# A change to a kernel

A Trainium2 kernel in raw Bass. Each change is traced through the code before it is run; then its result is given, and at the end why.

## The inputs

From the reference program:

~~~python
kernel_name = 'mk_hybrid_d2_jaxref_r8_eb51c3'
~~~

The reference program's inputs, by name, type and shape:

~~~text
L0_attn_a_x: float32 [4, 1024, 128]
L0_attn_a_Wq: float32 [128, 128]
L0_attn_a_Wk: float32 [128, 128]
L0_attn_a_Wv: float32 [128, 128]
L0_attn_b_Wq: float32 [128, 128]
L0_attn_b_Wk: float32 [128, 128]
L0_attn_b_Wv: float32 [128, 128]
L0_attn_b_Wff: float32 [128, 128]
L0_attn_b_bff: float32 [128]
L0_ffn_router_prob: float32 [4, 256, 4]
L0_ffn_norm_w: float32 [128]
L0_ffn_norm_b: float32 [128]
L0_ffn_q_w: float32 [128, 128]
L0_ffn_q_b: float32 [128]
L0_ffn_k_w: float32 [128, 128]
L0_ffn_k_b: float32 [128]
L0_ffn_v_w: float32 [128, 128]
L0_ffn_v_b: float32 [128]
L0_ffn_o_w: float32 [128, 128]
L0_ffn_o_b: float32 [128]
L1_attn_a_Wq: float32 [128, 1024]
L1_attn_a_bq: float32 [1024]
L1_attn_a_Wk: float32 [128, 1024]
L1_attn_a_bk: float32 [1024]
L1_attn_a_Wv: float32 [128, 1024]
L1_attn_a_bv: float32 [1024]
L1_attn_a_Wproj: float32 [1024, 128]
L1_attn_a_bproj: float32 [128]
L1_attn_a_wq_feat: float32 [64, 32]
L1_attn_a_wk_feat: float32 [64, 32]
L1_attn_b_Wq: float32 [128, 128]
L1_attn_b_Wk: float32 [128, 128]
L1_attn_b_Wv: float32 [128, 128]
L1_attn_b_Wg1: float32 [128, 16]
L1_attn_b_Wg2: float32 [16, 128]
L1_attn_b_bg2: float32 [128]
L1_attn_b_Wg: float32 [128, 128]
L1_attn_b_g_norm_w: float32 [8]
L1_attn_b_Wo: float32 [128, 128]
L1_ffn_router_ln_scale: float32 [128]
L1_ffn_router_ln_bias: float32 [128]
L1_ffn_router_w: float32 [8, 128]
L1_ffn_router_b: float32 [8]
L1_ffn_expert_ln_scale: float32 [8, 128]
L1_ffn_expert_ln_bias: float32 [8, 128]
L1_ffn_w1: float32 [8, 512, 128]
L1_ffn_b1: float32 [8, 512]
L1_ffn_w2: float32 [8, 128, 512]
L1_ffn_b2: float32 [8, 128]
~~~

## The kernel

This version passes the check below. Parts that the changes do not touch are left out, as marked.

~~~python
from contextlib import ExitStack
import concourse.bass as bass
from concourse import mybir
F32 = mybir.dt.float32
F32R = mybir.dt.float32r
BF16 = mybir.dt.bfloat16
ALU = mybir.AluOpType
ACT = mybir.ActivationFunctionType
AX = mybir.AxisListType.X
P = 128
D = 128
B = 4
T = 1024
TILES = T // P
NT = B * TILES
BANK = 512
MASKED = -1.0e30
LN_EPS = 1e-5
class Core:
    def __init__(self, nc, ctx):
        self.nc, self.ctx = nc, ctx
        self.x = ctx.enter_context(nc.sbuf_tensor("x_resident", [P, NT, D], F32))
# ... lines 23 to 28 stand in the diff
        self.x_in = [nc.alloc_semaphore(name=f"x_in{b}") for b in range(B)]
        self.passed = nc.alloc_semaphore(name="passed")
        self.stage = ""
    def sem(self, name):
        return self.nc.alloc_semaphore(name=f"{self.stage}_{name}")
    def sbuf(self, stage_ctx, name, shape, dtype=F32):
        return stage_ctx.enter_context(self.nc.sbuf_tensor(f"{self.stage}_{name}", shape, dtype))
def wait_past(engine, semaphore, value):
    if not (isinstance(value, int) and value <= 0):
        engine.wait_ge(semaphore, value)
def wait_apart(core, engine, semaphore, value):
    engine.wait_ge(semaphore, value)
# ... lines 41 to 46 left out
def load_stage(core, x_dram):
    nc = core.nc
    core.stage = "load"
    filled, shaped = core.sem("filled"), core.sem("shaped")
    with nc.Block() as block:
        @block.sync
        def _(sp):
            load_sequence(core, sp, x_dram, 0)
        @block.gpsimd
        def _(pool):
            pool.memset(core.ident[:], 0.0).then_inc(filled, 1)
            pool.wait_ge(filled, 1)
            pool.affine_select(out=core.ident[:], in_=core.ident[:], compare_op=ALU.not_equal, fill=1.0,
# ... lines 60 to 67 stand in the diff
            pool.wait_ge(shaped, 4)
            pool.tensor_copy(core.ident_bf[:], core.ident[:]).then_inc(shaped, 1)
            pool.wait_ge(shaped, 5)
class LayerNorm:
    STEPS = 2 * TILES
    def __init__(self, core, ctx, name="ln"):
        self.core = core
# ... lines 75 to 82 left out
        before = it * self.STEPS
# ... lines 84 to 88 left out
    def rstd_of(self, pool, it):
        wait_apart(self.core, pool, self.steps, (it + 1) * self.STEPS)
        pool.tensor_scalar(self.padded[:], self.moments[:, :, 1], LN_EPS, None, ALU.add).then_inc(self.padded_ready, 1)
        pool.wait_ge(self.padded_ready, it + 1)
        pool.tensor_tensor(self.rstd[:], self.padded[:], self.core.minus_half[:, 0:TILES], ALU.pow).then_inc(self.scaled, 1)
def causal_stage(core, x_dram, wq_t, wk_t, wv_t):
    nc, x, bank = core.nc, core.x, core.bank
    core.stage = "causal"
    scale = float(D) ** -0.5
    s_ = core.sem
    w_in, mask_made = s_("w_in"), s_("mask_made")
# ... lines 100 to 105 left out
    groups = [(qt, g) for qt in range(TILES) for g in range(qt // 4 + 1)]
    NG = len(groups)
    with ExitStack() as ctx:
        sb = lambda name, shape, dtype=F32: core.sbuf(ctx, name, shape, dtype)
# ... lines 110 to 115 left out
        top, shift, total, inverse = (sb("top", [P, TILES]), sb("shift", [P, TILES]), sb("total", [P, TILES]),
                                      sb("inverse", [P, TILES]))
# ... lines 118 to 120 left out
            def _(sp):
                sp.dma_start(wq[:], wq_t).then_inc(w_in, 16)
                sp.dma_start(wk[:], wk_t).then_inc(w_in, 16)
                sp.dma_start(wv[:], wv_t).then_inc(w_in, 16)
                for b in range(1, B):
                    load_sequence(core, sp, x_dram, b)
            @block.gpsimd
            def _(pool):
                pool.memset(above[:], 0.0).then_inc(mask_made, 1)
                pool.wait_ge(mask_made, 1)
                pool.affine_select(out=above[:], in_=above[:], compare_op=ALU.is_ge, fill=MASKED, base=0,
                                   pattern=[[-1, P]], channel_multiplier=1).then_inc(mask_made, 1)
                with pool.Fori(0, B) as it:
                    ln.rstd_of(pool, it)
# ... lines 135 to 196 left out
            def _(act):
                with act.Fori(0, B) as it:
                    for c in range(chunks):
                        act.wait_ge(turned, it * chunks + (c + 1))
                        act.activation(h_t[:, c * BANK:(c + 1) * BANK], bank[:, c, :], ACT.Copy).then_inc(ht_copied, 1)
                    for c in range(chunks):
                        act.wait_ge(projected, it * 6 + (1 + c))
                        act.activation(q_t[:, c * BANK:(c + 1) * BANK], bank[:, 2 + c, :],
                                       ACT.Copy).then_inc(qkv_copied, 1)
                    act.wait_ge(projected, it * 6 + 5)
                    act.activation(v[:, 0:4, :].rearrange("p i d -> p (i d)"), bank[:, 6, :],
                                   ACT.Copy).then_inc(qkv_copied, 1)
                    for qt in range(TILES):
                        s = 2 * (qt % 2)
                        act.wait_ge(shifted, it * TILES + (qt + 1))
                        if qt >= 2:
                            act.wait_ge(p_turned, it * NG + (1 + max(n for n, (q, _) in enumerate(groups)
                                                                     if q == qt - 2)))
                        row = bank[:, s:s + 2, :].rearrange("p b n -> p (b n)")[:, 0:(qt + 1) * P]
                        act.activation(p[:, qt % 2, 0:(qt + 1) * P], row, ACT.Exp, bias=shift[:, qt:qt + 1],
                                       scale=scale, accum_out=total[:, qt:qt + 1]).then_inc(probs, 1)
# ... lines 218 to 278 left out
    GROUP = 4
# ... lines 280 to 282 left out
        self.core, self.name, self.heads, self.kind = core, name, heads, kind
        self.width = D // heads
        self.groups = heads // self.GROUP
# ... lines 286 to 288 left out
        self.rows = sum(self.pairs) * self.width
        self.span = min(n for n in (32, 64, 128) if n >= self.rows + 2)
        self.per_tile = min(2, P // self.span)
        self.slabs = self.GROUP // self.per_tile
        self.gw = self.GROUP * self.width
        shape = [self.total, self.slabs, self.per_tile, self.parts, self.width, T]
# ... lines 295 to 297 left out
        core.stage = name
# ... lines 299 to 301 left out
        self.k_stack = core.sbuf(ctx, "k_stack", [P, self.SLOTS, self.slabs, T], kind)
# ... lines 303 to 314 left out
        for part in range(self.parts):
# ... lines 316 to 335 left out
def project_stage(core, hd, w, masked):
    nc, x, bank = core.nc, core.x, core.bank
    core.stage = hd.name + "_p"
    s_ = core.sem
    w_in, counted, factored, both_made, grow_made = (
        s_("w_in"), s_("counted"), s_("factored"), s_("both_made"), s_("grow_made"))
    normed, grown, biased, pads_set, ones_set = (
        s_("normed"), s_("grown"), s_("biased"), s_("pads_set"), s_("ones_set"))
# ... lines 344 to 346 left out
    kept, widened = s_("kept"), s_("widened")
# ... lines 348 to 353 left out
    with ExitStack() as ctx:
        sb = lambda name, shape, dtype=F32: core.sbuf(ctx, name, shape, dtype)
# ... lines 356 to 370 left out
        with nc.Block() as block:
            @block.sync
            def _(sp):
                for tile, source in ((wq, w["q"]), (wk, w["k"]), (wv, w["v"])):
                    sp.dma_start(tile[:, 0, :], source).then_inc(w_in, 16)
                sp.dma_start(out_bias[:], w["out_bias"].partition_broadcast(P)).then_inc(w_in, 16)
                if masked:
                    sp.dma_start(v_bias[:], w["v_bias"].partition_broadcast(P)).then_inc(w_in, 16)
                    for tile, source in ((q_bias, "q_bias"), (k_bias, "k_bias"), (norm_w, "norm_w"),
                                         (norm_b, "norm_b")):
                        sp.dma_start(tile[:], w[source].rearrange("(d o) -> d o", o=1)).then_inc(w_in, 16)
                sp.dma_start(hd.wo[:, 0, :], w["o"]).then_inc(hd.wo_in, 16)
                def store(b):
                    for n in range(2):
                        sp.wait_ge(last_sem, (2 * b + n + 1) * LASTS)
                        hd.store(sp, b, n)
                store(0)
                store(1)
                sp.wait_ge(ones_set, hd.SLOTS)
                hd.load(sp, 0)
                for b in range(2, B - 1):
                    store(b)
# ... lines 393 to 431 left out
            def _(dve):
# ... lines 433 to 446 left out
                def cut_rest(b, n):
                    for c in range(chunks):
# ... lines 449 to 452 left out
                        if hd.parts == 2:
                            wait_past(dve, parts_out[b % 2], b // 2 * 32 * hd.parts)
                            dst = parts[n][:, b % 2, 1, cols(c)]
                        else:
                            wait_past(dve, last_cut, 2 * b + n - 1)
                            wait_past(dve, second_cut, 2 * b + n - 1)
                            dst = rest[:, n, cols(c)]
                        if masked:
                            bias = (q_bias, k_bias)[n]
                            dve.scalar_tensor_tensor(dst, whole, bias[:], high, ALU.add,
                                                     ALU.subtract).then_inc(rest_cut, 1)
                        else:
                            dve.tensor_tensor(dst, whole, high, ALU.subtract).then_inc(rest_cut, 1)
                def cut_last(b, n):
                    dve.wait_ge(second_cut, 2 * b + n + 1)
                    wait_past(dve, parts_out[b % 2], b // 2 * 32 * hd.parts)
                    dve.tensor_tensor(parts[n][:, b % 2, 2, :], rest[:, n, :], parts[n][:, b % 2, 1, :],
                                      ALU.subtract).then_inc(last_cut, 1)
                def store_values(b):
                    for c in range(2):
                        dve.wait_ge(projected, b * 6 + (5 + c))
                        for g in range(hd.groups):
                            dst = hd.values[:, b * hd.groups + g, 4 * c:4 * c + 4, :].rearrange(
# ... lines 476 to 478 left out
                            if masked:
                                vb = v_bias[:, g * hd.gw:(g + 1) * hd.gw].rearrange("p (j e) -> p j e", e=hd.width)
                                vb = vb.unsqueeze(1).broadcast_to([P, 4, hd.GROUP, hd.width])
                                dve.tensor_tensor(dst, src, vb, ALU.add).then_inc(v_copied, 1)
                            else:
                                dve.tensor_copy(dst, src).then_inc(v_copied, 1)
# ... lines 485 to 491 left out
                for b in range(B):
# ... lines 493 to 498 left out
                    store_values(b)
                    if hd.parts == 3:
# ... lines 501 to 509 stand in the diff
                        wait_past(act, projected, (b - 1) * 6)
                        dst = h_t[:, b % 2, cols(c)]
                        if masked:
                            act.activation(dst, bank[:, c, :], ACT.Identity, bias=norm_b[:],
                                           scale=norm_w[:]).then_inc(ht_copied, 1)
                        else:
                            act.activation(dst, bank[:, c, :], ACT.Copy).then_inc(ht_copied, 1)
                def grow_rows(b):
                    act.wait_ge(widened, (b + 1) * OTHERS)
                    act.wait_ge(normed, (b + 1) * TILES)
                    for i in range(TILES):
                        row = x[:, b * TILES + i, :]
                        act.activation(row, row, ACT.Identity, bias=fall[:, b, i:i + 1],
                                       scale=grow[:, b, i:i + 1]).then_inc(grown, 1)
                def cut_high(b, n):
                    wait_past(act, parts_out[b % 2], b // 2 * 32 * hd.parts)
                    for c in range(chunks):
                        act.wait_ge(projected, b * 6 + (2 * n + c + 1))
                        dst, src = parts[n][:, b % 2, 0, cols(c)], bank[:, 2 + 2 * n + c, :]
                        if masked:
                            act.activation(dst, src, ACT.Identity, bias=(q_bias, k_bias)[n][:]).then_inc(high_cut, 1)
                        else:
                            act.activation(dst, src, ACT.Copy).then_inc(high_cut, 1)
                def cut_second(b, n):
                    act.wait_ge(rest_cut, 4 * b + 2 * n + 2)
                    act.activation(parts[n][:, b % 2, 1, :], rest[:, n, :], ACT.Copy).then_inc(second_cut, 1)
# ... lines 536 to 548 stand in the diff
                        keep_rows(weight)
                copy_turned(0)
                if masked:
# ... lines 552 to 567 left out
            def _(pe):
# ... lines 569 to 575 left out
                def project(b):
                    pe.wait_ge(ht_copied, (b + 1) * chunks)
                    if masked and b == 0:
                        pe.wait_ge(kept, 6)
# ... lines 580 to 590 left out
                    for c in range(2):
                        wait_past(pe, v_copied, (2 * (b - 1) + c + 1) * hd.groups)
# ... lines 593 to 601 left out
def attend_stage(core, hd):
    nc, bank = core.nc, core.bank
    core.stage = hd.name + "_a"
    s_ = core.sem
    G, W, T2 = hd.GROUP, hd.width, T // 2
    scale = float(D) ** -0.5
    LOADS, SLOTS, qk_in = hd.LOADS, hd.SLOTS, hd.qk_in
    q_stack, k_stack = hd.q_stack, hd.k_stack
    scored, maxed, top_made, high_made, shifts_made = (
        s_("scored"), s_("maxed"), s_("top_made"), s_("high_made"), s_("shifts_made"))
    shift_turned, shift_copied, shift_in = s_("shift_turned"), s_("shift_copied"), s_("shift_in")
    shifted, probs, mixed, mix_copied, mix_turned, inverted, written = (
        s_("shifted"), s_("probs"), s_("mixed"), s_("mix_copied"), s_("mix_turned"), s_("inverted"), s_("written"))
    RING, ITEMS, PAIRS = 3, 32, 16
    ST, MIX = 4, 7
    UNITS = 2 * hd.total
# ... lines 618 to 624 left out
    def loaded(u):
        return (u // 2 // SLOTS + 1) * 16 * LOADS
# ... lines 627 to 633 stand in the diff
        inverse = sb("inverse", [P, 4, G])
        p = sb("p", [P, 4, G, T2])
        with nc.Block() as block:
            @block.sync
            def _(sp):
                def shift_load(u):
                    qc = u % 2
                    sp.wait_ge(shift_copied, u + 1)
                    for part in range(2):
                        for h in range(hd.per_tile):
                            row = h * hd.span + hd.rows + part
                            heads = slice(part * G + h, part * G + G, hd.per_tile)
                            sp.dma_start(hd.plain(q_stack[row:row + 1, slot(u), :, qc * T2:(qc + 1) * T2]),
                                         hd.plain(shift_rows[heads, qc, :])).then_inc(shift_in, 16)
                hd.load(sp, 1)
                for u in range(UNITS):
                    shift_load(u)
                    if u == 0:
                        for n in range(2):
                            hd.store(sp, B - 1, n)
                        hd.load(sp, 2)
# ... lines 655 to 676 stand in the diff
                    wait_past(dve, written, u)
                    dve.reciprocal(inverse[:], rows[:, :, :, W]).then_inc(inverted, 1)
                    dve.wait_ge(inverted, u + 1)
                    b, g = u // 2 // hd.groups, u // 2 % hd.groups
                    dst = hd.mixed[:, b, u % 2 * 4:u % 2 * 4 + 4, g * hd.gw:(g + 1) * hd.gw].rearrange(
                        "p i (j e) -> p i j e", e=W)
                    dve.tensor_tensor(dst, rows[:, :, :, 0:W], inverse[:].unsqueeze(3).broadcast_to([P, 4, G, W]),
                                      ALU.mult).then_inc(written, 1)
# ... lines 685 to 701 left out
            def _(act):
                def exponential(u, kt, j):
# ... lines 704 to 707 left out
                    act.activation(p[:, kt % 4, j, :], bank[:, ST + n % RING, :], ACT.Exp,
                                   scale=scale).then_inc(probs, 1)
                def copy_shifts(u):
                    act.wait_ge(shift_turned, u + 1)
# ... lines 712 to 827 left out
    nc, x, bank = core.nc, core.x, core.bank
    core.stage = hd.name + "_o"
    s_ = core.sem
# ... lines 831 to 837 left out
            def _(dve):
                for b in range(B):
                    for c in range(2):
                        dve.wait_ge(projected, b * 2 + (c + 1))
                        for lo, hi, m, e in experts(masked, 4 * c, 4 * c + 4):
                            row = x[:, b * TILES + lo:b * TILES + hi, 0:m]
                            src = bank[:, 4 + b % 2 * 2 + c, (lo - 4 * c) * P:(hi - 4 * c) * P].rearrange(
                                "p (i d) -> p i d", d=D)[:, :, 0:m]
                            dve.tensor_tensor(row, row, src, ALU.add).then_inc(added, 1)
            @block.scalar
            def _(act):
                for b in range(B):
                    for c in range(2):
                        act.wait_ge(turned, b * 2 + (c + 1))
                        wait_past(act, projected, (b - 1) * 2)
                        act.activation(m_t[:, b % 2, c * BANK:(c + 1) * BANK], bank[:, b % 2 * 2 + c, :],
                                       ACT.Copy).then_inc(copied, 1)
            @block.tensor
            def _(pe):
                def turn(b):
                    for c in range(2):
                        wait_past(pe, copied, (b - 2) * 2 + c + 1)
                        for i in range(4):
                            last = pe.transpose(bank[:, b % 2 * 2 + c, i * P:(i + 1) * P], hd.mixed[:, b, 4 * c + i, :],
                                                core.ident[:])
                        last.then_inc(turned, 1)
                pe.wait_ge(hd.wo_in, 16)
                turn(0)
                turn(1)
                for b in range(B):
                    for c in range(2):
                        pe.wait_ge(copied, b * 2 + (c + 1))
                        wait_past(pe, added, ((b - 2) * 2 + c + 1) * ADDS)
                        for lo, hi, m, e in experts(masked, 4 * c, 4 * c + 4):
                            for t in range(lo, hi):
                                last = pe.matmul(bank[:, 4 + b % 2 * 2 + c, (t - 4 * c) * P:(t - 4 * c) * P + m],
                                                 m_t[:, b % 2, t * P:(t + 1) * P], wo[:, e, 0:m], start=True, stop=True)
                        last.then_inc(projected, 1)
                    if b + 2 < B:
                        turn(b + 2)
def heads_layer(core, name, heads, w, masked, kind):
    with ExitStack() as ctx:
        hd = Heads(core, ctx, name, heads, kind)
# ... lines 881 to 884 left out
    def __init__(self, core, ctx, second_eps=None, spare=0):
        self.core, self.second_eps = core, second_eps
# ... lines 887 to 933 left out
def kernel_attention_stage(core, w, ahead):
    nc, x, bank = core.nc, core.x, core.bank
    core.stage = "lin"
    s_ = core.sem
    H, DH, F, HT = 16, 64, 32, 4
    small_in, bias_in, weight_in = s_("small_in"), s_("bias_in"), [s_(f"{n}_in") for n in "qkvo"]
    filled, own_made, picks_made, spreads_made = s_("filled"), s_("own_made"), s_("picks_made"), s_("spreads_made")
    widened, folded, fold_copied = s_("widened"), s_("folded"), s_("fold_copied")
# ... lines 942 to 950 left out
    SPREAD, OUT = (4, 5, 0, 7), (7, 0)
    STATS = 2 * TILES
    with ExitStack() as ctx:
        sb = lambda name, shape, dtype=F32: core.sbuf(ctx, name, shape, dtype)
# ... lines 955 to 965 left out
        ones, tiny, own = sb("ones", [P, 1]), sb("tiny", [P, 1]), sb("own", [P, 4])
# ... lines 967 to 976 left out
            def _(sp):
                sp.wait_ge(filled, 2)
                for tile, source in ((feat_q, w["fq"]), (feat_k, w["fk"])):
                    for k in range(2):
                        sp.dma_start(tile[k * DH:(k + 1) * DH, k * F:(k + 1) * F], source).then_inc(small_in, 16)
                sp.dma_start(wq[:], w["q"].rearrange("(t p) d -> p t d", p=P)).then_inc(weight_in[0], 16)
                sp.dma_start(wk[:], w["k"].rearrange("(t p) d -> p t d", p=P)).then_inc(weight_in[1], 16)
                for tile, source in ((bq, w["bq"]), (bk, w["bk"]), (bv, w["bv"])):
                    sp.dma_start(tile[:], source).then_inc(bias_in, 16)
                sp.dma_start(out_bias[:], w["out_bias"].partition_broadcast(P)).then_inc(bias_in, 16)
                sp.dma_start(wv[:], w["v"].rearrange("(t p) d -> p t d", p=P)).then_inc(weight_in[2], 16)
                sp.dma_start(wo[:], w["o"].rearrange("(t p) d -> p t d", p=P)).then_inc(weight_in[3], 16)
                ahead.load(sp)
# ... lines 990 to 1282 left out
EXPERTS, HIDDEN, HC = 8, 512, 4
ROUTER_EPS = 1e-6
class MixtureWeights:
    GROUPS, PER = 4, EXPERTS // 4
    def __init__(self, core, ctx, name, w):
        core.stage = self.name = name
        self.w = w
        sb = lambda n, shape, dtype=F32: core.sbuf(ctx, n, shape, dtype)
        self.w1, self.w2 = sb("raw_w1", [P, EXPERTS, HIDDEN]), sb("raw_w2", [P, EXPERTS * HC, D])
        self.b1, self.b2 = sb("raw_b1", [P, EXPERTS * HC]), sb("b2", [P, EXPERTS])
        self.scale, self.shift = sb("scale", [P, EXPERTS]), sb("shift", [P, EXPERTS])
        self.router_w, self.router_b = sb("router_w", [P, EXPERTS]), sb("router_b", [P, EXPERTS])
        self.router_scale, self.router_shift = sb("router_scale", [P, 1]), sb("router_shift", [P, 1])
        self.router_in, self.small_in = core.sem("router_in"), core.sem("small_in")
        self.w1_in = [core.sem(f"w1_in{g}") for g in range(self.GROUPS)]
        self.w2_in = [core.sem(f"w2_in{g}") for g in range(self.GROUPS)]
    def rows(self, g):
        return slice(g * self.PER, (g + 1) * self.PER), slice(g * self.PER * HC, (g + 1) * self.PER * HC)
    def load(self, sp):
        w = self.w
        for tile, name in ((self.router_w, "router_w"), (self.router_scale, "router_scale"),
                           (self.router_shift, "router_shift")):
            sp.dma_start(tile[:], w[name]).then_inc(self.router_in, 16)
        sp.dma_start(self.router_b[:], w["router_b"].partition_broadcast(P)).then_inc(self.router_in, 16)
        for tile, name in ((self.scale, "scale"), (self.shift, "shift"), (self.b1, "b1"), (self.b2, "b2")):
            sp.dma_start(tile[:], w[name]).then_inc(self.small_in, 16)
        for g in range(self.GROUPS):
            experts, chunks = self.rows(g)
            sp.dma_start(self.w1[:, experts, :], w["w1"][experts].rearrange("e d n -> d e n")).then_inc(
# ... lines 1312 to 1314 left out
def mixture_layer(core, name, raw, out_dram=None):
    nc, x, bank = core.nc, core.x, core.bank
    E = EXPERTS
    CHUNKS, STEPS, LAG, RING, GATES = B * T // BANK, EXPERTS * HC, 5, 8, 4
    TOTAL, ROUND = CHUNKS * STEPS, 2 * STEPS
    TURN_AT = 10
    HID, OUT, TURN, ROUTE = 0, 4, 6, 7
    PRODUCTS = ((0, 0), (0, 1), (1, 0))
    with ExitStack() as ctx:
        GROUPS, PER = raw.GROUPS, raw.PER
        core.stage = name
        w1 = [core.sbuf(ctx, f"w1_{part}", [P, E, HIDDEN], F32R) for part in ("high", "low")]
        w2 = [core.sbuf(ctx, f"w2_{part}", [P, E * HC, D], F32R) for part in ("high", "low")]
        b1 = core.sbuf(ctx, "b1_folded", [P, E * HC])
        x_parts = [core.sbuf(ctx, f"x_{part}", [P, T], F32R) for part in ("high0", "low0", "high1", "low1")]
        gates_dram = nc.dram_tensor(f"{name}_gates_t", [E, B * T], F32, kind="Internal").ap()
        core.stage = name + "_r"
        s_ = core.sem
        mask_made, prep, prep_mm, widened = s_("mask_made"), s_("prep"), s_("prep_mm"), s_("widened")
# ... lines 1334 to 1341 stand in the diff
        stored = s_("stored")
        sb = lambda name, shape, dtype=F32: core.sbuf(ctx, name, shape, dtype)
        core.stage = name + "_f"
        front = Front(core, ctx, second_eps=ROUTER_EPS)
        core.stage = name + "_r"
        wr_scaled, shift_wide, bias = sb("wr_scaled", [P, E]), sb("shift_wide", [P, P]), sb("bias", [P, E])
        earlier = sb("earlier", [P, E, E])
        logit, e_ = sb("logit", [P, TILES, E]), sb("e", [P, TILES, E])
# ... lines 1350 to 1353 left out
        core.stage = name + "_e"
# ... lines 1355 to 1357 left out
        part, total = sb("part", [P, BANK]), sb("total", [P, 2, BANK])
        with nc.Block() as block:
            @block.sync
            def _(sp):
                def store_gates(b):
                    sp.wait_ge(gates_copied, b + 1)
                    dst = gates_dram[:, b * T:(b + 1) * T].rearrange("e (i p) -> e i p", p=P)
                    sp.dma_start(dst, gates_rows[:]).then_inc(gates_out, 16)
                    sp.wait_ge(gates_out, 16 * (b + 1))
                def store_chunk(c):
                    sp.wait_ge(added, c + 1)
                    dst = out_dram[c // 2, c % 2 * BANK:(c % 2 + 1) * BANK].rearrange("(i p) d -> p i d", p=P)
                    sp.dma_start(dst, x[:, c * 4:(c + 1) * 4, :]).then_inc(stored, 16)
# ... lines 1371 to 1383 left out
            def _(pool):
                front.on_gpsimd(pool, 0)
                pool.memset(earlier[:], 1.0).then_inc(mask_made, 1)
                pool.wait_ge(mask_made, 1)
                pool.affine_select(out=earlier[:], in_=earlier[:], compare_op=ALU.is_gt, fill=0.0, base=0,
                                   pattern=[[1, E], [-1, E]], channel_multiplier=0).then_inc(mask_made, 1)
                for g in range(GROUPS):
                    if g == 2:
                        front.on_gpsimd(pool, 1)
                    pool.wait_ge(w2_cut, g + 1)
                    rows = raw.rows(g)[1]
                    pool.tensor_tensor(w2[1][:, rows, :], raw.w2[:, rows, :], w2[0][:, rows, :].bitcast(F32),
                                       ALU.subtract).then_inc(w2_rest_cut, 1)
                for b in range(2, B):
                    front.on_gpsimd(pool, b)
            @block.vector
            def _(dve):
# ... lines 1401 to 1405 left out
                def route(b, t):
# ... lines 1407 to 1411 left out
                    elif t in (25, 29):
# ... lines 1413 to 1416 left out
                        high = x_parts[b % 2 * 2][:, c * BANK:(c + 1) * BANK]
                        dve.tensor_copy(high, front.h_t[:, c * BANK:(c + 1) * BANK]).then_inc(kept, 1)
                    elif t in (26, 30):
                        c = (t - 26) // 4
                        dve.wait_ge(kept, b * 4 + 2 * c + 1)
                        high, low = (x_parts[b % 2 * 2 + k][:, c * BANK:(c + 1) * BANK] for k in range(2))
                        dve.tensor_tensor(low, front.h_t[:, c * BANK:(c + 1) * BANK], high.bitcast(F32),
                                          ALU.subtract).then_inc(kept, 1)
# ... lines 1425 to 1432 left out
                    elif t == 35:
                        after(b, 2)
                        step(b, 3, dve.tensor_tensor(logit[:], logit[:],
                                                     row_max[:].unsqueeze(2).broadcast_to([P, TILES, E]), ALU.subtract))
                    elif t == 40:
                        dve.wait_ge(exped, b + 1)
                        mine = e_[:].unsqueeze(3).broadcast_to([P, TILES, E, E])
                        other = e_[:].unsqueeze(2).broadcast_to([P, TILES, E, E])
                        step(b, 4, dve.tensor_tensor(above[:], other, mine, ALU.is_gt))
                    elif t == 41:
                        mine = e_[:].unsqueeze(3).broadcast_to([P, TILES, E, E])
                        other = e_[:].unsqueeze(2).broadcast_to([P, TILES, E, E])
# ... lines 1445 to 1450 stand in the diff
                        after(b, 6)
                        step(b, 7, dve.tensor_tensor(above[:], above[:], equal[:], ALU.add))
                    elif t == 44:
                        after(b, 7)
                        step(b, 8, dve.tensor_reduce(rank[:], above[:], AX, ALU.add))
                    elif t == 45:
                        after(b, 8)
                        step(b, 9, dve.scalar_tensor_tensor(chosen[:], rank[:], 1.5, e_[:], ALU.is_lt, ALU.mult))
# ... lines 1459 to 1464 left out
                    elif t == 48:
                        after(b, 11)
                        wait_past(dve, gates_turned, b)
                        dve.tensor_tensor(gates[:].rearrange("p e i -> p i e"), chosen[:],
                                          row_inv[:].unsqueeze(2).broadcast_to([P, TILES, E]),
                                          ALU.mult).then_inc(gates_made, 1)
                def cut_hidden(n):
# ... lines 1472 to 1474 left out
                    dve.tensor_tensor(h_parts[1][:, slot, :], h[:, slot, :], h_parts[0][:, slot, :].bitcast(F32),
                                      ALU.subtract).then_inc(cut, 1)
                def gated_part(q):
                    c, e = q // E, q % E
                    dve.wait_ge(met, HC * (q + 1))
# ... lines 1480 to 1484 left out
                    dst = total[:, c % 2, :] if e == 0 else part[:]
                    dve.scalar_tensor_tensor(dst, bank[:, OUT + q % 2, :], raw.b2[:, e:e + 1], gate[:, e % GATES, :],
                                             ALU.add, ALU.mult).then_inc(gated, 1)
                def add_part(q):
                    c, e = q // E, q % E
# ... lines 1490 to 1493 left out
                    dve.tensor_tensor(total[:, c % 2, :], total[:, c % 2, :], part[:], ALU.add).then_inc(summed, 1)
                def add_chunk(c):
# ... lines 1496 to 1528 stand in the diff
                gated_at = {max(8 + HC * q, (11, 13)[min(q, 1)]): q for q in range(TOTAL // HC - 2)}
                for n in range(TOTAL):
                    cut_hidden(n)
                    s = n % STEPS
# ... lines 1533 to 1535 left out
                        add_part(gated_at[n - 1])
                    if n >= STEPS and s == TURN_AT + 2:
                        add_chunk(n // STEPS - 1)
# ... lines 1539 to 1550 stand in the diff
                    gated_part(q)
                    add_part(q)
                add_chunk(CHUNKS - 1)
            @block.scalar
            def _(act):
                def route(b, t):
                    if t in (20, 24):
                        c = (t - 20) // 4
                        act.wait_ge(front.turned, 2 * b + c + 1)
                        if c == 0:
                            wait_past(act, kept, b * 4)
                            wait_past(act, routed, b)
                        act.activation(front.h_t[:, c * BANK:(c + 1) * BANK], bank[:, ROUTE, :],
                                       ACT.Copy).then_inc(front.copied, 1)
                    elif t == 38:
                        act.wait_ge(steps, b * 11 + 3)
                        act.activation(e_[:], logit[:], ACT.Exp).then_inc(exped, 1)
                    elif t == 54:
# ... lines 1569 to 1578 stand in the diff
                    act.activation(w2[0][:, rows, :], raw.w2[:, rows, :], ACT.Copy).then_inc(w2_cut, 1)
                def cut_high(n):
# ... lines 1581 to 1591 stand in the diff
                    if n < STEPS and n % (PER * HC) == 0:
                        act.wait_ge(b1_done, n // (PER * HC) + 1)
                    wait_past(act, cut, n - RING + 1)
                    act.activation(h[:, n % RING, :], bank[:, HID + n % 4, :], ACT.Gelu,
                                   bias=b1[:, n % STEPS:n % STEPS + 1]).then_inc(active, 1)
                    if n:
# ... lines 1598 to 1609 stand in the diff
            @block.tensor
            def _(pe):
                def route(b, t):
# ... lines 1613 to 1623 left out
                    elif t == 28:
                        pe.wait_ge(front.copied, 2 * b + 2)
                        for i in range(TILES):
                            last = pe.matmul(bank[:, ROUTE, i * E:(i + 1) * E], front.h_t[:, i * P:(i + 1) * P],
                                             wr_scaled[:], start=True, stop=True)
                        last.then_inc(routed, 1)
                    elif t == 52:
                        pe.wait_ge(gates_made, b + 1)
# ... lines 1632 to 1637 stand in the diff
                            last = pe.matmul(bank[:, TURN, e * HC + c:e * HC + c + 1], raw.w1[:, e, c * P:(c + 1) * P],
                                             raw.shift[:, e:e + 1], start=True, stop=True)
                    last.then_inc(folded, 1)
                def to_hidden(n):
# ... lines 1642 to 1651 stand in the diff
                                         x_parts[b % 2 * 2 + half][:, c % 2 * BANK:(c % 2 + 1) * BANK],
                                         start=(k == 0), stop=(k == 2))
                    last.then_inc(hidden, 1)
                def to_output(n):
                    s, q = n % STEPS, n // HC
                    if n < STEPS and s % (PER * HC) == 0:
                        pe.wait_ge(w2_rest_cut, s // (PER * HC) + 1)
                    pe.wait_ge(cut, n + 1)
                    if n % HC == 0:
# ... lines 1661 to 1665 left out
                def turn_chunk(c):
                    pe.wait_ge(summed, (c + 1) * (E - 1))
                    wait_past(pe, added, c)
                    if c == 0:
                        pe.wait_ge(b1_done, GROUPS)
                    for i in range(4):
                        last = pe.transpose(bank[:, TURN, i * P:(i + 1) * P], total[:, c % 2, i * P:(i + 1) * P],
                                            core.ident[:])
                    last.then_inc(turned, 1)
# ... lines 1675 to 1682 stand in the diff
                    to_hidden(n)
                    if n >= LAG:
                        to_output(n - LAG)
                    if n >= STEPS and n % STEPS == TURN_AT:
# ... lines 1687 to 1694 stand in the diff
                    to_output(n)
                turn_chunk(CHUNKS - 1)
def recurrent_stage(core, w, ahead):
    nc, x, bank = core.nc, core.x, core.bank
    core.stage = "rec"
    s_ = core.sem
    H, DH, RANK, PAIRS, UNITS = 16, 8, 16, 8, 16
    NORM, GATE_SCALE, Q_SCALE = 1e-5, 1.0 / 16.0, float(DH) ** -0.5
    w_in, filled, made, folded, fold_copied = s_("w_in"), s_("filled"), s_("made"), s_("folded"), s_("fold_copied")
# ... lines 1704 to 1712 left out
    DECAY, VALUE, KEY, QUERY, GATHERED, TAIL = 0, 1, 2, 4, 6, 7
    ORDER = (3, 0, 1, 2)
    y_turned, y_copied, out_done, added = s_("y_turned"), s_("y_copied"), s_("out_done"), s_("added")
    with ExitStack() as ctx:
        sb = lambda name, shape, dtype=F32: core.sbuf(ctx, name, shape, dtype)
# ... lines 1718 to 1726 left out
        high = [sb(f"{n}_high", [P, T], F32R) for n in ("q", "k", "v", "decay")]
        low = [sb(f"{n}_low", [P, T], F32R) for n in ("q", "k", "v", "decay")]
# ... lines 1729 to 1734 left out
        with nc.Block() as block:
            @block.sync
            def _(sp):
                for tile, source in ((wq, "q"), (wk, "k"), (wv, "v"), (wg, "g"), (wo, "o"), (g1, "g1"), (g2, "g2"),
                                     (g_bias, "g_bias")):
                    sp.dma_start(tile[:], w[source]).then_inc(w_in, 16)
                sp.dma_start(norm[:], w["norm"].rearrange("(o v) -> o v", o=1).broadcast_to([H, DH])).then_inc(w_in, 16)
                ahead.load(sp)
            @block.gpsimd
            def _(pool):
                pool.memset(gather[:], 0.0).then_inc(filled, 1)
                with pool.Fori(0, B) as it:
                    front.on_gpsimd(pool, it)
# ... lines 1748 to 1991 left out
        core = Core(nc, ctx)
# ... lines 1993 to 2078 left out
    for name, source, swapped in _LAYOUT:
# ... lines 2080 to 2094 left out
~~~

## The check

Each version is built for the chip and then run in the instruction-level simulator with its race detector on. The run must end, and the outputs must be finite and agree with the reference within bounds. A version can fail by a data race, a semaphore race, a deadlock, NaN or inf, wrong values, a read of memory that it has not written, or a refusal by the build. The simulator fills memory that was never written with NaN and refuses most reads of bytes that still belong to an earlier tile.

## Change 1, to the kernel above

~~~diff
--- before.py
+++ after.py
@@ -23,6 +23,7 @@
         self.ident = ctx.enter_context(nc.sbuf_tensor("ident", [P, P], F32))
         self.ident_bf = ctx.enter_context(nc.sbuf_tensor("ident_bf", [P, P], BF16))
         self.minus_half = ctx.enter_context(nc.sbuf_tensor("minus_half", [P, 2 * TILES], F32))
+        self.minus_one = ctx.enter_context(nc.sbuf_tensor("minus_one", [P, 1], F32))
         self.one = ctx.enter_context(nc.sbuf_tensor("one", [P, 1], F32))
         self.bank = ctx.enter_context(nc.psum_tensor("banks", [P, 8, BANK], F32))
         self.keep = ctx.enter_context(nc.sbuf_tensor("keep", [P, 4], F32))
@@ -60,8 +61,9 @@
                                base=0, pattern=[[-1, P]], channel_multiplier=1).then_inc(shaped, 1)
             pool.memset(core.minus_half[:], -0.5).then_inc(filled, 1)
             pool.memset(core.one[:], 1.0).then_inc(filled, 1)
+            pool.memset(core.minus_one[:], -1.0).then_inc(filled, 1)
             pool.memset(core.keep[:], 1.0).then_inc(filled, 1)
-            pool.wait_ge(filled, 4)
+            pool.wait_ge(filled, 5)
             for e in range(1, 4):
                 pool.affine_select(out=core.keep[:, e:e + 1], in_=core.keep[:, e:e + 1], compare_op=ALU.is_ge, fill=0.0,
                                    base=(D >> e) - 1, pattern=[[0, 1]], channel_multiplier=-1).then_inc(shaped, 1)
@@ -501,9 +503,9 @@
                         cut_last(b, 1)
             @block.scalar
             def _(act):
-                def ones(dst, shape):
+                def constant(dst, shape, value):
                     source = core.ident[:, 0:1].unsqueeze(2).broadcast_to([P] + shape)
-                    return act.activation(dst, source, ACT.Identity, bias=core.one[:], scale=0.0)
+                    return act.activation(dst, source, ACT.Identity, bias=value[:], scale=0.0)
                 def copy_turned(b):
                     for c in range(chunks):
                         act.wait_ge(turned, b * chunks + (c + 1))
@@ -536,13 +538,13 @@
                 def fill_pads(b):
                     pads = hd.values[:, b * hd.groups:(b + 1) * hd.groups].rearrange(
                         "p g i (j r) -> p (g i j) r", r=32)[:, :, hd.width:32]
-                    ones(pads, [hd.groups * TILES * hd.GROUP, 32 - hd.width]).then_inc(pads_set, 1)
+                    constant(pads, [hd.groups * TILES * hd.GROUP, 32 - hd.width], core.one).then_inc(pads_set, 1)
                 def keep_rows(weight):
                     for e in range(1, 4):
                         act.activation(weight[:, e, :], weight[:, 0, :], ACT.Copy,
                                        scale=core.keep[:, e:e + 1]).then_inc(kept, 1)
                 for k in range(hd.SLOTS):
-                    ones(hd.k_stack[:, k], [hd.slabs, T]).then_inc(ones_set, 1)
+                    constant(hd.k_stack[:, k], [hd.slabs, T], core.minus_one).then_inc(ones_set, 1)
                 act.wait_ge(w_in, 16 * NW)
                 if masked:
                     for weight in (wq, wk):
@@ -627,7 +629,7 @@
     with ExitStack() as ctx:
         sb = lambda name, shape, dtype=F32: core.sbuf(ctx, name, shape, dtype)
         halves = sb("halves", [P, 2, 4, G])
-        top = sb("top", [P, 4, G])
+        top = sb("top", [P, 2, 4, G])
         shift = sb("shift", [P, 4, 2, G], BF16)
         shift_rows = sb("shift_rows", [8, 2, T2], hd.kind)
         mix = sb("mix", [P, T2])
@@ -655,22 +657,27 @@
                     if u >= 2 and u % 2 == 0 and u // 2 + 2 < hd.total:
                         sp.wait_ge(shifted, u * ITEMS)
                         hd.load(sp, u // 2 + 2)
+            @block.gpsimd
+            def _(pool):
+                for u in range(UNITS):
+                    pool.wait_ge(top_made, u + 1)
+                    wait_past(pool, shift_turned, u)
+                    pool.tensor_copy(shift[:, :, 0, :], top[:, u % 2]).then_inc(high_made, 1)
+                    pool.wait_ge(high_made, u + 1)
+                    pool.tensor_tensor(shift[:, :, 1, :], top[:, u % 2], shift[:, :, 0, :], ALU.subtract).then_inc(shifts_made, 1)
             @block.vector
             def _(dve):
                 def maximum(u, m):
                     a, i, half, at = m // 8, m // 2 % 4, m % 2, place(u, m)
+                    if m == 0:
+                        wait_past(dve, top_made, u)
                     dve.wait_ge(scored, u * PAIRS + (m + 1))
                     dve.tensor_reduce(halves[:, half, i, 2 * a:2 * a + 2], bank[:, at:at + 2, :], AX,
                                       ALU.max).then_inc(maxed, 1)
                 def shifts(u):
                     dve.wait_ge(maxed, (u + 1) * PAIRS)
-                    wait_past(dve, shift_turned, u)
-                    dve.tensor_tensor(top[:], halves[:, 0], halves[:, 1], ALU.max).then_inc(top_made, 1)
-                    dve.wait_ge(top_made, u + 1)
-                    dve.tensor_scalar(shift[:, :, 0, :], top[:], -1.0, None, ALU.mult).then_inc(high_made, 1)
-                    dve.wait_ge(high_made, u + 1)
-                    dve.scalar_tensor_tensor(shift[:, :, 1, :], top[:], -1.0, shift[:, :, 0, :], ALU.mult,
-                                             ALU.subtract).then_inc(shifts_made, 1)
+                    wait_past(dve, shifts_made, u - 1)
+                    dve.tensor_tensor(top[:, u % 2], halves[:, 0], halves[:, 1], ALU.max).then_inc(top_made, 1)
                 def write_mixed(u, at):
                     rows = bank[:, at, :].rearrange("p (i j r) -> p i j r", i=4, j=G)
                     dve.wait_ge(mix_turned, u + 1)
@@ -1334,8 +1341,8 @@
         routed, steps, exped, gates_turned, gates_copied, gates_out, kept, gates_made = (
             s_("routed"), s_("steps"), s_("exped"), s_("gates_turned"), s_("gates_copied"), s_("gates_out"), s_("kept"),
             s_("gates_made"))
-        folded, b1_done, w1_scaled, w1_cut, w2_cut, w2_rest_cut = (
-            s_("folded"), s_("b1_done"), s_("w1_scaled"), s_("w1_cut"), s_("w2_cut"), s_("w2_rest_cut"))
+        folded, b1_done, w1_cut, w1_rest_cut, w2_cut, w2_rest_cut = (
+            s_("folded"), s_("b1_done"), s_("w1_cut"), s_("w1_rest_cut"), s_("w2_cut"), s_("w2_rest_cut"))
         gate_in = [s_(f"gate_in{k}") for k in range(GATES)]
         hidden, active, high_cut, cut, met = s_("hidden"), s_("active"), s_("high_cut"), s_("cut"), s_("met")
         gated, summed, turned, added = s_("gated"), s_("summed"), s_("turned"), s_("added")
@@ -1445,6 +1452,7 @@
                         step(b, 5, dve.tensor_tensor(equal[:], other, mine, ALU.is_equal))
                     elif t == 42:
                         after(b, 5)
+                        wait_past(dve, mask_made, 2)
                         tie = earlier[:].unsqueeze(1).broadcast_to([P, TILES, E, E])
                         step(b, 6, dve.tensor_tensor(equal[:], equal[:], tie, ALU.mult))
                     elif t == 43:
@@ -1496,33 +1504,30 @@
                     dve.wait_ge(turned, c + 1)
                     rows = x[:, c * 4:(c + 1) * 4, :].rearrange("p i d -> p (i d)")
                     dve.tensor_tensor(rows, rows, bank[:, TURN, :], ALU.add).then_inc(added, 1)
-                def cut_w1(g, part):
-                    rows = raw.rows(g)[0]
-                    high, low = (tile[:, rows, :] for tile in w1)
-                    if part == 0:
-                        dve.wait_ge(w1_scaled, PER * (g + 1))
-                        dve.tensor_copy(high, raw.w1[:, rows, :]).then_inc(w1_cut, 1)
-                    else:
-                        dve.wait_ge(w1_cut, 2 * g + 1)
-                        dve.tensor_tensor(low, raw.w1[:, rows, :], high.bitcast(F32), ALU.subtract).then_inc(w1_cut, 1)
+                def rest_w1(e):
+                    dve.wait_ge(w1_cut, e + 1)
+                    dve.scalar_tensor_tensor(w1[1][:, e, :], raw.w1[:, e, :], raw.scale[:, e:e + 1],
+                                             w1[0][:, e, :].bitcast(F32), ALU.mult, ALU.subtract).then_inc(w1_rest_cut, 1)
                 def fold_b1(g):
                     rows = raw.rows(g)[1]
-                    dve.wait_ge(folded, g + 1)
+                    dve.wait_ge(folded, max(g + 1, 2))
                     dve.tensor_tensor(b1[:, rows], bank[:, TURN, rows], raw.b1[:, rows], ALU.add).then_inc(b1_done, 1)
                 route(0, 2)
                 dve.wait_ge(raw.router_in, 64)
-                dve.wait_ge(mask_made, 2)
                 dve.tensor_scalar(wr_scaled[:], raw.router_w[:], raw.router_scale[:], None, ALU.mult).then_inc(widened, 1)
                 dve.tensor_copy(shift_wide[:], raw.router_shift[:].broadcast_to([P, P])).then_inc(widened, 1)
+                dve.wait_ge(raw.small_in, 64)
+                for e in range(PER):
+                    rest_w1(e)
                 route(0, 12)
-                dve.wait_ge(raw.small_in, 64)
-                fold_b1(0)
-                cut_w1(0, 0)
-                cut_w1(0, 1)
-                dve.wait_ge(prep_mm, 1)
-                dve.tensor_tensor(bias[:], bank[:, ROUTE, 0:E], raw.router_b[:], ALU.add).then_inc(prep, 1)
                 for t in (25, 26, 29, 30):
                     route(0, t)
+                for g in range(2):
+                    fold_b1(g)
+                for e in range(PER, 2 * PER):
+                    rest_w1(e)
+                dve.wait_ge(prep_mm, 1)
+                dve.tensor_tensor(bias[:], bank[:, TURN, E * HC:E * HC + E], raw.router_b[:], ALU.add).then_inc(prep, 1)
                 dve.wait_ge(prep, 1)
                 for t in (33, 34, 35):
                     route(0, t)
@@ -1539,12 +1544,12 @@
                     if n < 6:
                         for t in ((40, 41), (42,), (43, 44), (45, 46), (47,), (48,))[n]:
                             route(0, t)
-                    g, at = n // (PER * HC) + 1, n % (PER * HC)
+                    g, at = n // (PER * HC) + 2, n % (PER * HC)
                     if g < GROUPS:
-                        if at == 3:
+                        if at == 6:
                             fold_b1(g)
-                        if at in (4, 5):
-                            cut_w1(g, at - 4)
+                        if at in (6, 7):
+                            rest_w1(g * PER + at - 6)
                     if n // ROUND + 1 < B:
                         route(n // ROUND + 1, n % ROUND)
                 for q in range(TOTAL // HC - 2, TOTAL // HC):
@@ -1569,10 +1574,11 @@
                         act.wait_ge(gates_turned, b + 1)
                         wait_past(act, gates_out, b * 16)
                         act.activation(gates_rows[:], bank[0:E * TILES, ROUTE, 0:P], ACT.Copy).then_inc(gates_copied, 1)
-                def scale_w1(g, e):
-                    act.wait_ge(folded, g + 1)
-                    act.activation(raw.w1[:, g * PER + e, :], raw.w1[:, g * PER + e, :], ACT.Copy,
-                                   scale=raw.scale[:, g * PER + e:g * PER + e + 1]).then_inc(w1_scaled, 1)
+                def cut_w1(e):
+                    if e % PER == 0:
+                        act.wait_ge(raw.w1_in[e // PER], 16)
+                    act.activation(w1[0][:, e, :], raw.w1[:, e, :], ACT.Copy,
+                                   scale=raw.scale[:, e:e + 1]).then_inc(w1_cut, 1)
                 def cut_w2(g):
                     rows = raw.rows(g)[1]
                     act.wait_ge(raw.w2_in[g], 16)
@@ -1581,11 +1587,13 @@
                     act.wait_ge(active, n + 1)
                     wait_past(act, met, n - RING + 1)
                     act.activation(h_parts[0][:, n % RING, :], h[:, n % RING, :], ACT.Copy).then_inc(high_cut, 1)
-                for e in range(PER):
-                    scale_w1(0, e)
+                act.wait_ge(raw.small_in, 64)
+                for e in range(E):
+                    cut_w1(e)
                 for t in range(0, 25):
                     route(0, t)
                 cut_w2(0)
+                cut_w2(1)
                 route(0, 38)
                 for n in range(TOTAL):
                     act.wait_ge(hidden, n + 1)
@@ -1598,12 +1606,9 @@
                         cut_high(n - 1)
                     if n == 10:
                         route(0, 54)
-                    g, at = n // (PER * HC) + 1, n % (PER * HC)
-                    if g < GROUPS:
-                        if at in (1, 3):
-                            scale_w1(g, at // 2)
-                        if at == 5:
-                            cut_w2(g)
+                    g, at = n // (PER * HC) + 2, n % (PER * HC)
+                    if g < GROUPS and at == 5:
+                        cut_w2(g)
                     if n // ROUND + 1 < B:
                         route(n // ROUND + 1, n % ROUND)
                 cut_high(TOTAL - 1)
@@ -1632,6 +1637,9 @@
                         pe.transpose(bank[0:E * TILES, ROUTE, 0:P], gates[:].rearrange("p e i -> p (e i)"),
                                      core.ident[:]).then_inc(gates_turned, 1)
                 def fold_shift(g):
+                    if g >= 2:
+                        pe.wait_ge(b1_done, g)
+                        pe.wait_ge(prep, 1)
                     pe.wait_ge(raw.w1_in[g], 16)
                     for e in range(g * PER, (g + 1) * PER):
                         for c in range(HC):
@@ -1642,10 +1650,10 @@
                     c, s = n // STEPS, n % STEPS
                     e, part_of = s // HC, s % HC
                     b = c // 2
-                    if s == 0 and c % 2 == 0:
-                        pe.wait_ge(kept, b * 4 + 4)
-                    if c == 0 and s % (PER * HC) == 0:
-                        pe.wait_ge(w1_cut, 2 * (s // (PER * HC)) + 2)
+                    if s == 0:
+                        pe.wait_ge(kept, b * 4 + 2 * (c % 2) + 2)
+                    if c == 0 and s % HC == 0:
+                        pe.wait_ge(w1_rest_cut, e + 1)
                     wait_past(pe, active, n - 3)
                     for k, (a, half) in enumerate(PRODUCTS):
                         last = pe.matmul(bank[:, HID + n % 4, :], w1[a][:, e, part_of * P:(part_of + 1) * P],
@@ -1675,8 +1683,9 @@
                 pe.wait_ge(raw.small_in, 64)
                 fold_shift(0)
                 pe.wait_ge(widened, 2)
-                pe.matmul(bank[:, ROUTE, 0:E], shift_wide[:], raw.router_w[:], start=True, stop=True).then_inc(prep_mm, 1)
-                pe.wait_ge(prep, 1)
+                pe.matmul(bank[:, TURN, E * HC:E * HC + E], shift_wide[:], raw.router_w[:],
+                          start=True, stop=True).then_inc(prep_mm, 1)
+                fold_shift(1)
                 for t in range(0, 29):
                     route(0, t)
                 for n in range(TOTAL):
@@ -1687,8 +1696,8 @@
                         turn_chunk(n // STEPS - 1)
                     if n == 9:
                         route(0, 52)
-                    if n < STEPS and n % (PER * HC) == 0 and n // (PER * HC) + 1 < GROUPS:
-                        fold_shift(n // (PER * HC) + 1)
+                    if n in (3, 11):
+                        fold_shift(2 + n // 8)
                     if n // ROUND + 1 < B:
                         route(n // ROUND + 1, n % ROUND)
                 for n in range(TOTAL - LAG, TOTAL):
~~~

### Trace

1. Hunks in order.
- Core: new SBUF `minus_one` [P,1].
- load_stage: one more memset; the `filled` wait goes 4 to 5.
- project ACT: `ones` becomes `constant(dst, shape, value)`. Pads take `core.one`, `k_stack` takes `core.minus_one`.
- attend: `top` becomes [P,2,4,G]. The high/low split moves to a new gpsimd block without negation, and the DVE waits change.
- mixture semaphores: `w1_scaled` goes, `w1_rest_cut` comes.
- DVE: the `mask_made` wait moves to t==42. `rest_w1(e)` replaces `cut_w1`, `fold_b1` waits for at least 2, and `bias` reads TURN columns 32..39.
- ACT: `cut_w1(e)` writes `w1[0]` with the scale; `cut_w2(1)` moves before the loop.
- PE: `fold_shift` gains guards and moves to the start and n=3, 11. The `kept` wait is finer, and the `w1_rest_cut` wait is per expert.

2. load_stage. `filled` is incremented by ident, minus_half, one, minus_one and keep: 5. `wait_ge(filled, 5)` needs all of them. `minus_one` is therefore written before the Block ends, in a stage ahead of project_stage, under the name that `constant` receives.

3. Sign of the shift. Old: rows held bf16(-top) and its residual, against k rows of +1. New: high = bf16(top), low = top - high, against -1. The sum is -(high+low), the same value, since rounding is symmetric. Pads keep +1, so the denominator column `rows[:, :, :, W]` is unaffected. ACT gives 0·ident + (-1). The only uses of `ones` in printed lines are both renamed; the rest of that ACT block is left out.

4. attend, pool against DVE. Could pool read `top` early? It waits `top_made >= u+1`. Could DVE overwrite `top[:, u%2]` while pool reads unit u-2? `wait_past(dve, shifts_made, u - 1)` means units 0..u-2 are finished; u=2 needs 1, u=3 needs 2. Pool's low step reads the high step's output after `wait_ge(high_made, u + 1)`. Overwriting `shift` for u waits `shift_turned >= u`, so PE has turned u-1, and PE's turn needs both halves through `shifts_made`, whose count per unit is unchanged (PE's line is left out). All operands are SBUF, legal for GpSimd.

5. Removed DVE waits. `wait_ge(top_made, u + 1)` formerly also ordered the read of `halves` before the next `tensor_reduce` into it. The Trainium skill says same-engine order on VectorE does not make dependent accesses safe. The new `if m == 0: wait_past(dve, top_made, u)` replaces it: at u=1, m=0 it needs 1, produced by shifts(0). Single-buffered `halves` means shifts(0) must already precede maximum(1,0), so this wait cannot block on later work. u=0 skips it. At the last unit, pool consumes the last `top_made`; nothing is left pending.

6. Mixture w1. ACT `cut_w1(e)` waits `small_in` 64 (four DMAs) and `w1_in[e // PER]` at e=0,2,4,6. DVE `rest_w1(e)` waits `w1_cut >= e+1`, hence the raw load through ACT, and waits `small_in` itself. low = raw·scale - high, the residual as before. `raw.w1` is no longer scaled in place, so PE `fold_shift` reading it unscaled at any time races with nothing and still computes the right fold.
PE reads `w1[0]` and `w1[1]` for expert e after `w1_rest_cut >= e+1`; high is covered because DVE waited for it. At n=0: 1; n=4: 2; n=28: 8.

7. Bank TURN. PE order: fold 0 (columns 0..7), the prep matmul (32..39), fold 1 (8..15). Can DVE read while PE writes the bank? `fold_b1(0)` waits `max(1,2)=2`, after fold 1; matmuls complete in order, so the prep matmul is done too. `bias` also waits `prep_mm`. The next PE write is fold_shift(2), behind `b1_done >= 2` and `prep >= 1`, so all three reads are done. fold_shift(3) needs `b1_done >= 3`, after fold_b1(2) has read 16..23. `turn_chunk(0)` needs `b1_done` 4. Each start=True clears written bits over the bank, but not data, per the Trainium skill's PSUM page. Every matmul here is a single-shot group, so the values survive.

8. Bank ROUTE. The prep matmul left it, so dropping PE's `prep` wait before `route(0, t)` frees nothing still being read. Logits need the bias: DVE's `wait_ge(prep, 1)` stands before t=33.

9. Start-up cycle? ACT does all eight cuts, dependent only on loads. DVE: route(0,2), widened, rest 0 and 1, route(0,12). PE: fold 0, widened, fold 1, then transposes that need DVE's 12. ACT copies at 20 and 24; DVE 25..30 follow. PE 28 gives logits. DVE fold_b1(0), (1), rest 2 and 3, bias, 33..35; ACT 38. No closed chain.
Does the early route(0,12) need the lost `mask_made` wait for the front's pool work? route(b,12) for b>=1 has no such fresh wait, so the front must carry its own wait (body left out). `earlier` is read at t==42 behind `wait_past(dve, mask_made, 2)`.

10. Loop cycle? DVE: n=6 gives fold_b1(2) and rest 4, n=7 rest 5, n=14 fold_b1(3) and rest 6, n=15 rest 7. fold_b1(2) needs `folded` 3 from PE n=3, whose guards were met before DVE's loop. PE n=11 fold_shift(3) needs DVE n=6. cut_hidden(6) needs hidden 6, already issued, and gated_part(0) only starts at DVE n=11. DVE n=14 needs PE n=11. PE n=16 needs rest 4 (DVE n=6); n=24 needs rest 6 (DVE n=14), whose cuts need ACT steps up to 14. ACT n=16 needs `b1_done` 3, n=24 needs 4. All point backwards.

11. w2. ACT issues groups 0, 1, then n=5 gives group 2 and n=13 group 3; g=4 is stopped by `g < GROUPS`. `w2_cut` reaches 4 in order. Pool's pause at g==2 for front 1 needs DVE's early route(1, ·) steps, reached at n about 2. PE first needs `w2_rest_cut` 3 at n=21.

12. `kept`. Chunk 0 waits 2 (t=25, 26), chunk 1 waits 4; b=1: 6 and 8; last, c=7: 3·4+2+2=16, the total. Each matches the half read by `c % 2 * BANK`. The wait is at s==0 of every chunk, so the second half is not read unguarded.

13. Space grows by 64 bytes for `top` and one tiny tile. The total cannot be formed.

14. No fault found. The riskiest new access is the shared TURN bank, closed by `pe.wait_ge(b1_done, g)`, `pe.wait_ge(prep, 1)` and `max(g + 1, 2)`. Next is `halves`, closed by the `top_made` wait. The forecast is a pass, with residual risk in the left-out front and PE lines.

Verdict before the run: it passes the check (chance of passing: 87 in 100).

### Result

The version passed the check. It also gave the right result on a Trainium2 chip.

## Why change 1 passed

A near version failed with a data race:

~~~text
PsumBankConflict: PSUM bank conflict (core 0): DVE READ(banks) and the earlier PE WRITE(banks) both use PSUM bank 6, partitions 0-31, and nothing orders them: the earlier instruction is PE instruction #10189 and engine DVE is only synchronized with PE instructions through #10180.
Prior Instruction I-29539 :  PE Matmult out=[dt.float32@banks_set+3087:[[4096, 128], [1, 1]]] in=[dt.float32@mix1_shift_set+3:[[8, 128], [1, 1]], dt.float32@mix1_raw_w1_set+1920:[[4096, 128], [1, 128]]] start_tensor_calc=True stop_tensor_calc=True tile_size=(128, 128) tile_position=(0, 0)  update:S[mix1_r_folded]++1
[cut]
~~~

From that version to this one:

~~~diff
--- before.py
+++ after.py
@@ -1511,5 +1511,5 @@
                 def fold_b1(g):
                     rows = raw.rows(g)[1]
-                    dve.wait_ge(folded, g + 1)
+                    dve.wait_ge(folded, max(g + 1, 2))
                     dve.tensor_tensor(b1[:, rows], bank[:, TURN, rows], raw.b1[:, rows], ALU.add).then_inc(b1_done, 1)
                 route(0, 2)
@@ -1521,10 +1521,10 @@
                     rest_w1(e)
                 route(0, 12)
-                fold_b1(0)
                 for t in (25, 26, 29, 30):
                     route(0, t)
+                for g in range(2):
+                    fold_b1(g)
                 for e in range(PER, 2 * PER):
                     rest_w1(e)
-                fold_b1(1)
                 dve.wait_ge(prep_mm, 1)
                 dve.tensor_tensor(bias[:], bank[:, TURN, E * HC:E * HC + E], raw.router_b[:], ALU.add).then_inc(prep, 1)
@@ -1638,4 +1638,7 @@
                                      core.ident[:]).then_inc(gates_turned, 1)
                 def fold_shift(g):
+                    if g >= 2:
+                        pe.wait_ge(b1_done, g)
+                        pe.wait_ge(prep, 1)
                     pe.wait_ge(raw.w1_in[g], 16)
                     for e in range(g * PER, (g + 1) * PER):
~~~

The easiest place to break is PSUM bank TURN = 6. It now takes fold 0, the prep matmul and fold 1 on PE with no DVE read of the bank between them. `dve.wait_ge(folded, max(g + 1, 2))` holds even `fold_b1(0)` until fold 1 has finished.

The near version had `dve.wait_ge(folded, g + 1)`, so `fold_b1(0)` could read after count 1 while fold 1 was still writing. The message fits. Output offset 3087 is 6·512 + 15, and `raw_w1_set+1920` is 3·512 + 3·128, with `shift_set+3`. That is expert 3, chunk 3: the last matmul of `fold_shift(1)`, which updates `folded`. The DVE instruction is not named; it is likely `fold_b1(0)`, since it alone waits for count 1.

Disjoint columns do not help. The skill's PSUM page states the rule: two engines on one bank and quadrant must be ordered, whatever the address. The message names the bank and the partitions, and it reports this pair as unordered.

The opposite direction, folds 2 and 3 writing while DVE still reads, is closed by `pe.wait_ge(b1_done, g)` and `pe.wait_ge(prep, 1)`. No run of a version lacking only those two lines is shown.

The trace in hindsight. The forecast was right. Step 7 decided it: it names the shared bank, `max(1,2)=2` and both PE guards, and its columns 0..7, 8..15 and 32..39 recount correctly.

One statement is too wide. Step 5 says same-engine order "does not make dependent accesses safe"; the skill's measurement is of a read after a write, whereas `halves` is a write after a read. The printed `top_made` wait closes it either way.

Step 10 counts too low. In the printed ACT loop `cut_high(n - 1)` runs in step n, after `hidden` n+1. `cut_hidden`, which reads `h_parts[0]`, therefore needs `hidden` 8 for n=6, not 6, and ACT step 15 for n=14, not 14. Its conclusion stands: these need PE n=7 and n=15, which come before the PE waits at n=11 and n=24 that depend on them.

Step 9's "transposes that need DVE's 12" and "the front must carry its own wait", step 11's "reached at n about 2" and step 4's PE turn rest on left-out lines. The pass settles those doubts for the checker, and the chip run gave the right result.

To carry over. When matmuls into one PSUM bank are issued ahead of another engine's reads of it, check that each reader's wait covers the last write already allowed into that bank, and that later writes wait for every reader, even where columns are disjoint.
